# A change to a kernel

A Trainium2 kernel in Tile for eight cores. Each change is traced through the code before it is run; then its result is given, and at the end why.

## The inputs

From the reference program:

~~~python
kernel_name = 'mk_decoder_postln_d1_seqx_r8_509149'
~~~

The reference program's inputs, by name, type and shape, before any split over the cores:

~~~text
x: bfloat16 [4, 256, 256]
ctx_2048: bfloat16 [4, 256, 256]
mask_BxSxS2_ff0: bfloat16 [4, 256, 256]
L0_attn_Wqkv: bfloat16 [256, 2560]
L0_attn_Wo: bfloat16 [2048, 256]
L0_xattn_wq: bfloat16 [256, 256]
L0_xattn_bq: bfloat16 [256]
L0_xattn_wk: bfloat16 [256, 256]
L0_xattn_bk: bfloat16 [256]
L0_xattn_wv: bfloat16 [256, 256]
L0_xattn_bv: bfloat16 [256]
L0_xattn_wo: bfloat16 [256, 256]
L0_xattn_bo: bfloat16 [256]
L0_ffn_Wr: bfloat16 [16, 256]
L0_ffn_br: bfloat16 [16]
L0_ffn_W1: bfloat16 [1024, 256]
L0_ffn_W2: bfloat16 [256, 1024]
~~~

## The kernel

This version passes the check below.

~~~python
import numpy as np
import concourse.bass as bass
import concourse.tile as tile
from concourse import mybir
F32 = mybir.dt.float32
BF = mybir.dt.bfloat16
FH = mybir.dt.float16
ALU = mybir.AluOpType
ACTF = mybir.ActivationFunctionType
AX = mybir.AxisListType
MAGIC = 1536.0
NEG = -1.0e30
ORDER = ((3, 256), (0, 64), (1, 128), (2, 192))
def input_shard_spec():
    return {
        "x": (("core_a", "core_b"), None, None),
        "ctx_2048": (("core_a", "core_b"), None, None),
        "mask_BxSxS2_ff0": (("core_a", "core_b"), None, None),
    }
def _tables():
    d = 128
    inv = 1.0 / (10000.0 ** (np.arange(0, d, 2, dtype=np.float32) / d))
    ang = np.outer(np.arange(256, dtype=np.float32), inv).astype(np.float32)
    cos = np.concatenate([np.cos(ang), np.cos(ang)], axis=1).T
    sin = np.concatenate([np.sin(ang), np.sin(ang)], axis=1).T
    sgn = np.where(np.arange(128) < 64, 1.0, -1.0)[:, None].astype(np.float32)
    neg = -60000.0
    blobs = []
    for h in range(2):
        pos = 2 * np.arange(128) + h
        ms = []
        for b, n in ORDER:
            m = np.where(np.arange(n)[None, :] <= pos[b * 32:b * 32 + 32, None], 0.0, neg)
            ms.append(np.concatenate([m] * 4, axis=0))
        blobs.append(np.concatenate(ms, axis=1))
    tabh = np.stack(blobs).astype(np.float16)
    he = np.zeros((128, 2), np.float32)
    for i in range(128):
        he[i, (i // 16) % 2] = 1.0
    tabc = np.concatenate([cos, -sin * sgn, np.eye(128), he], axis=1).astype(np.float16)
    e16 = np.zeros((16, 1024), np.float16)
    for f in range(1024):
        e16[f // 64, f] = 1.0
    return np.ascontiguousarray(tabh), np.ascontiguousarray(tabc), e16
def kernel(tc, ins, outs):
    nc = tc.nc
    out = outs[0]
    tabh_np, tabc_np, e16_np = _tables()
    tabh_d = nc.inline_tensor(tabh_np, name="tabh")
    tabc_d = nc.inline_tensor(tabc_np, name="tabc")
    e16_d = nc.inline_tensor(e16_np, name="e16")
    x_d, ctx_d, mask_d = ins["x"], ins["ctx_2048"], ins["mask_BxSxS2_ff0"]
    with (
        tc.sbuf_pool(name="w", bufs=1) as wp,
        tc.sbuf_pool(name="r", bufs=4) as rp,
        tc.psum_pool(name="ps", bufs=1) as pp,
    ):
        cnt = [0]
        def W(shape, dt=FH, name=None):
            cnt[0] += 1
            return wp.tile(shape, dt, name=f"{name or 't'}_{cnt[0]}")
        NB = {"s": 3, "tp": 2, "mm": 2, "y": 1}
        class Pinned:
            def __init__(self, eng):
                self.eng = eng
            def __getattr__(self, name):
                f = getattr(self.eng, name)
                def call(*a, **k):
                    r = f(*a, **k)
                    tc.keep_in_program_order(r)
                    return r
                return call
        pe_, act, dve, pool = Pinned(nc.tensor), Pinned(nc.scalar), Pinned(nc.vector), Pinned(nc.gpsimd)
        def PS(tag, shape, dt=F32):
            cnt[0] += 1
            return pp.tile(shape, dt, name=f"{tag}_{cnt[0]}", tag=tag, bufs=NB[tag])
        cuts = (0, 16, 48, 80, 112, 128)
        evt = [W([128, 8, 256], BF, name=f"every{i}") for i in range(5)]
        evs = [evt[i][cuts[i]:cuts[i + 1]] for i in range(5)]
        wqkv_d = ins["L0_attn_Wqkv"].rearrange("(t p) n -> p t n", p=128)
        wqkv = W([128, 2, 2560], BF, name="wqkv")
        xT = W([128, 2, 256], BF, name="xT")
        nc.sync.dma_start_transpose(out=xT[:], in_=x_d[0, :, :])
        nc.scalar.dma_start(out=wqkv[:, :, 2048:2304], in_=wqkv_d[:, :, 2048:2304])
        tabc = W([128, tabc_np.shape[1]], name="tabc")
        nc.scalar.dma_start(out=tabc[:], in_=tabc_d[:, :])
        cosk, sink = tabc[:, 0:256], tabc[:, 256:512]
        ident = tabc[:, 512:640]
        nc.scalar.dma_start(out=wqkv[:, :, 0:512], in_=wqkv_d[:, :, 0:512])
        pid = nc.sync.partition_id()
        h = pid % 2
        cmask = W([128, 640], name="tabh")
        nc.sync.dma_start(out=cmask[:], in_=tabh_d[bass.ds(h, 1), :, :].rearrange("o p n -> p (o n)"))
        nc.scalar.dma_start(out=wqkv[:, :, 512:1024], in_=wqkv_d[:, :, 512:1024])
        nc.scalar.dma_start(out=wqkv[:, :, 2304:2560], in_=wqkv_d[:, :, 2304:2560])
        nc.sync.dma_start(out=wqkv[:, :, 1024:2048], in_=wqkv_d[:, :, 1024:2048])
        wo_a = W([128, 16, 256], BF, name="woa")
        nc.sync.dma_start(out=wo_a[:], in_=ins["L0_attn_Wo"].rearrange("(h p) n -> p h n", p=128))
        ctxT = W([128, 2, 256], BF, name="ctxT")
        wkT = W([128, 2, 256], BF, name="wkT")
        wvT = W([128, 2, 256], BF, name="wvT")
        w1T = W([128, 2, 1024], BF, name="w1T")
        w2T = W([128, 8, 256], BF, name="w2T")
        wrT = W([128, 2, 16], BF, name="wrT")
        nc.sync.dma_start_transpose(out=wrT[:], in_=ins["L0_ffn_Wr"][:, :])
        nc.sync.dma_start_transpose(out=ctxT[:], in_=ctx_d[0, :, :])
        nc.sync.dma_start_transpose(out=wkT[:], in_=ins["L0_xattn_wk"][:, :])
        nc.sync.dma_start_transpose(out=wvT[:], in_=ins["L0_xattn_wv"][:, :])
        nc.sync.dma_start_transpose(out=w1T[:], in_=ins["L0_ffn_W1"][:, :])
        nc.sync.dma_start_transpose(out=w2T[:], in_=ins["L0_ffn_W2"][:, :])
        maskt = W([128, 256], BF, name="maskt")
        nc.sync.dma_start(out=maskt[:].unsqueeze(1), in_=mask_d[0].rearrange("(i two) c -> i two c", two=2)[:, bass.ds(h, 1), :])
        peb = [W([128, 384], name="pe") for _ in range(4)]
        for p in range(4):
            pool.memset(peb[p][:], 0.0)
        wqn = W([128, 2, 256], BF, name="wqn")
        won = W([128, 2, 256], BF, name="won")
        bqk = W([128, 2, 2], BF, name="bqk")
        brow = W([1, 528], BF, name="brow")
        e16 = W([16, 1024], name="e16")
        pool.dma_start(out=wqn[:], in_=ins["L0_xattn_wq"].rearrange("(t p) n -> p t n", p=128))
        nc.sync.dma_start(out=bqk[:, 0, :], in_=ins["L0_xattn_bq"].rearrange("(t p) -> p t", p=128))
        nc.sync.dma_start(out=bqk[:, 1, :], in_=ins["L0_xattn_bk"].rearrange("(t p) -> p t", p=128))
        nc.sync.dma_start(out=won[:], in_=ins["L0_xattn_wo"].rearrange("(t p) n -> p t n", p=128))
        nc.sync.dma_start(out=brow[:, 0:256], in_=ins["L0_xattn_bv"].rearrange("(o n) -> o n", o=1))
        nc.sync.dma_start(out=brow[:, 256:512], in_=ins["L0_xattn_bo"].rearrange("(o n) -> o n", o=1))
        nc.sync.dma_start(out=brow[:, 512:528], in_=ins["L0_ffn_br"].rearrange("(o n) -> o n", o=1))
        nc.sync.dma_start(out=e16[:], in_=e16_d[:, :])
        ones = W([1, 128], name="ones")
        dve.memset(ones[:], 1.0)
        mhalf = W([128, 1], F32, name="mhalf")
        dve.memset(mhalf[:], -0.5)
        lnsts = W([128, 3, 9], F32, name="lnsts")
        dve.memset(lnsts[:], 0.0)
        dve.memset(lnsts[:, :, 8:9], 256 * 1e-5)
        scr = W([128, 1], F32, name="scr")
        act.activation(scr[:], mhalf[:], ACTF.Tanh)
        wz = W([128, 512], name="wz")
        dve.memset(wz[:], 0.0)
        def warm(n, rhs, lhs):
            wps = PS("mm", [128, 512])
            for _ in range(n):
                pe_.matmul(wps[:], lhsT=lhs, rhs=rhs, start=True, stop=True)
        warm(5, wz[:], wz[:, 0:128])
        def fill(n, ps, cols=512):
            for _ in range(n):
                pe_.matmul(ps[:, 0:cols], lhsT=wz[:, 0:128], rhs=wz[:, 0:cols], start=True, stop=True)
        vpid = nc.vector.partition_id()
        vh = vpid % 2
        xoT = W([128, 2, 128], BF, name="xoT")
        dve.tensor_copy(xoT[:].unsqueeze(2), xT[:].rearrange("p t (i two) -> p t two i", two=2)[:, :, bass.ds(vh, 1), :])
        csq = W([128, 2, 128], name="csq")
        tv = tabc[:, 0:512].rearrange("p (m i two) -> p m two i", m=2, two=2)
        dve.tensor_copy(csq[:, 0].unsqueeze(1), tv[:, 0, bass.ds(vh, 1), :])
        dve.tensor_scalar(csq[:, 1].unsqueeze(1), tv[:, 1, bass.ds(vh, 1), :], -1.0, None, ALU.mult)
        cosq, sinq = csq[:, 0], csq[:, 1]
        def k_mm(g):
            kp = PS("mm", [128, 2, 256])
            lo = 2048 + g * 128
            for t in range(2):
                pe_.matmul(kp[:, 0, :], lhsT=wqkv[:, t, lo:lo + 128], rhs=xT[:, t, :], start=(t == 0), stop=(t == 1))
            for s in range(2):
                for t in range(2):
                    pe_.matmul(kp[s * 64:s * 64 + 64, 1, :], lhsT=wqkv[:, t, lo + 64 - s * 64:lo + 128 - s * 64],
                               rhs=xT[:, t, :], start=(t == 0), stop=(t == 1))
            return kp
        kr = W([128, 2, 2, 256], name="kr")
        cs = tabc[:, 0:512].rearrange("p (m n) -> p m n", m=2)
        def k_rope(src, g):
            kt = W([128, 2, 256], name=f"kt{g}")
            dve.tensor_tensor(kt[:], src, cs, ALU.mult)
            return kt
        def k_add(eng, kt, g):
            eng.tensor_tensor(kr[:, 0, g], kt[:, 0], kt[:, 1], ALU.add)
            eng.tensor_tensor(kr[0:64, 1, g], kt[64:128, 0], kt[64:128, 1], ALU.add)
            eng.tensor_tensor(kr[64:128, 1, g], kt[0:64, 0], kt[0:64, 1], ALU.add)
        kp0 = k_mm(0)
        k_add(dve, k_rope(kp0[:], 0), 0)
        def wq_scale(wn, am=None):
            if am is None:
                am = W([128, 2], F32, name="wam")
                dve.tensor_reduce(am[:], wn[:], AX.X, ALU.max, apply_absolute_value=True)
            sc = W([128, 2], F32, name="wsc")
            dve.tensor_scalar(sc[:], am[:], 1.0 / 127.0, 1e-8, ALU.mult, ALU.max)
            iv = W([128, 2], F32, name="wiv")
            dve.reciprocal(iv[:], sc[:])
            return sc, iv
        def wq_clip(eng, wn, iv):
            a = W([128, 2, 256], name="wqa")
            b = W([128, 2, 256], name="wqb")
            for i in range(2):
                eng.tensor_scalar(a[:, i], wn[:, i], iv[:, i:i + 1], MAGIC, ALU.mult, ALU.add)
            for i in range(2):
                eng.tensor_scalar(b[:, i], a[:, i], MAGIC - 127.0, MAGIC + 127.0, ALU.max, ALU.min)
            return b
        qa = W([128, 4, 16, 32], name="qa")
        qb = W([128, 4, 16, 32], name="qb")
        cq = cosq.rearrange("p (b t) -> p b t", b=4).unsqueeze(1).to_broadcast([128, 4, 4, 32])
        sq = sinq.rearrange("p (b t) -> p b t", b=4).unsqueeze(1).to_broadcast([128, 4, 4, 32])
        def q_mm(c, tag):
            qps = PS(tag, [128, 4, 128])
            for j in range(4):
                hd = c * 4 + j
                for t in range(2):
                    pe_.matmul(qps[:, j, :], lhsT=wqkv[:, t, hd * 128:(hd + 1) * 128], rhs=xoT[:, t, :],
                               start=(t == 0), stop=(t == 1))
            return qps
        def q_evac(qps, c):
            qsb = W([128, 4, 128], name=f"qsb{c}")
            act.copy(qsb[:], qps[:])
            return qsb
        def q_rope(qsb, c):
            srcv = qsb[:].rearrange("p h (b t) -> p h b t", b=4)
            for q, tab in ((qa, cq), (qb, sq)):
                (pool if q is qb and c >= 1 else dve).tensor_tensor(q[:, :, c * 4:(c + 1) * 4, :].rearrange("p b h t -> p h b t"), srcv, tab, ALU.mult)
        q0 = q_mm(0, "s")
        qs0 = q_evac(q0, 0)
        q_rope(qs0, 0)
        q1 = q_mm(1, "s")
        qs1 = q_evac(q1, 1)
        kp1 = k_mm(1)
        q_rope(qs1, 1)
        kc1 = W([128, 2, 256], name="kc1")
        act.copy(kc1[:], kp1[:])
        SC = 0.08838834764831845 / 30.0
        outT = W([128, 16, 4, 32], name="outT")
        sums = W([128, 16], F32, name="sums")
        rinv = W([128, 16], F32, name="rinv")
        nmx = W([128, 16], F32, name="nmx")
        units = (((3, 0, 256), (0, 256, 64)), ((1, 0, 128), (2, 128, 192)))
        cofs = (0, 320)
        pTs = [W([128, 2, 3, 128], name="pT") for _ in range(4)]
        sp, pes, tpt = {}, {}, {}
        def S(p):
            if p > 7:
                return
            sps = sp[p] = PS("s", [128, 320])
            hq = p // 2
            for blk, lo, n in units[p % 2]:
                for m in range(2):
                    pe_.matmul(sps[:, lo:lo + n], lhsT=(qa, qb)[m][:, blk, 4 * hq:4 * hq + 4, :], rhs=kr[:, m, hq // 2, 0:n],
                               start=(m == 0), stop=(m == 1))
        def tanh(p):
            if p < 8:
                act.activation(sp[p][:], sp[p][:], ACTF.Tanh, scale=SC)
        def rowmax(p, i):
            if p > 7:
                return
            blk, lo, n = units[p % 2][i]
            co = cofs[p % 2] + lo
            k = 2 * p + i
            dve.tensor_tensor_reduce(out=sp[p][:, lo:lo + n], in0=sp[p][:, lo:lo + n], in1=cmask[:, co:co + n],
                                     scale=-30.0, scalar=3.0e38, op0=ALU.add, op1=ALU.min, accum_out=nmx[:, k:k + 1])
        def exp_(p):
            pes[p] = peb[p % 4]
            for i, (blk, lo, n) in enumerate(units[p % 2]):
                k = 2 * p + i
                act.activation(pes[p][:, lo:lo + n], sp[p][:, lo:lo + n], ACTF.Exp, scale=-1.0,
                               bias=nmx[:, k:k + 1], accum_out=sums[:, k:k + 1])
        def recip(p):
            dve.reciprocal(rinv[:, 2 * p:2 * p + 2], sums[:, 2 * p:2 * p + 2])
        def norm(p):
            for i, (blk, lo, n) in enumerate(units[p % 2]):
                k = 2 * p + i
                if p < 6:
                    pool.tensor_scalar(pes[p][:, lo:lo + n], pes[p][:, lo:lo + n], rinv[:, k:k + 1], 0.0, ALU.mult, ALU.add)
                else:
                    dve.tensor_scalar(pes[p][:, lo:lo + n], pes[p][:, lo:lo + n], rinv[:, k:k + 1], None, ALU.mult)
        chunks = (((3, 0), (3, 1), (0, 0)), ((1, 0), (2, 0), (2, 1)))
        def transp(p):
            tpt[p] = PS("tp", [128, 3, 128], FH)
            for i in range(3):
                pe_.transpose(tpt[p][:, i, :], pes[p][:, i * 128:(i + 1) * 128], ident)
        def evacP(p, cp=dve.tensor_copy):
            if p >= 0:
                cp(pTs[p // 2][:, p % 2], tpt[p][:])
        pvs = {}
        def pv(quad):
            g, pT = quad // 2, pTs[quad]
            o = pvs[quad] = PS("mm", [128, 4, 4, 32])
            for u in range(2):
                for i, (blk, kb) in enumerate(chunks[u]):
                    pe_.matmul(o[:, blk], lhsT=vsb[:, kb, g * 128:(g + 1) * 128], rhs=pT[:, u, i, :],
                               start=(kb == 0), stop=(kb == 1 or blk < 2))
        def pv_evac(quad):
            ov = outT[:, quad * 4:(quad + 1) * 4].rearrange("p h b t -> p b h t")
            (dve.tensor_copy if quad == 0 else act.copy)(ov, pvs[quad][:])
        yps = PS("y", [128, 256])
        def wo_mm(quad, i0=0, i1=4):
            for hd in range(quad * 4 + i0, quad * 4 + i1):
                pe_.matmul(yps[:], lhsT=outT[:, hd, :, :], rhs=wo_a[:, hd, :], start=(hd == 0), stop=(hd == 15))
                if hd == 0:
                    for t in range(2):
                        pe_.matmul(yps[:, t * 128:(t + 1) * 128], lhsT=xoT[:, t, :], rhs=ident, start=False, stop=False)
        S(0)
        S(1)
        tanh(0)
        kt1 = k_rope(kc1[:], 1)
        vps = PS("mm", [128, 2, 256])
        for kb in range(2):
            for t in range(2):
                pe_.matmul(vps[:, kb, :], lhsT=xT[:, t, kb * 128:(kb + 1) * 128], rhs=wqkv[:, t, 2304:2560],
                           start=(t == 0), stop=(t == 1))
        vsb = W([128, 2, 256], name="vsb")
        q2 = q_mm(2, "tp")
        rowmax(0, 0)
        rowmax(0, 1)
        S(2)
        q3 = q_mm(3, "tp")
        he = W([128, 2], F32, name="he")
        bk32 = W([128, 2], F32, name="bk32")
        for p in range(8):
            tanh(p + 1)
            if p == 0:
                act.copy(vsb[:], vps[:])
            exp_(p)
            if p == 0:
                qs2 = q_evac(q2, 2)
            if p == 1:
                qs3 = q_evac(q3, 3)
            if p < 7:
                rowmax(p + 1, 0)
                evacP(p - 2)
                rowmax(p + 1, 1)
                if p == 5:
                    pv_evac(0)
            if p == 0:
                k_add(dve, kt1, 1)
            if p == 7:
                evacP(5)
            recip(p)
            if p == 2:
                q_rope(qs3, 3)
            norm(p)
            if p == 2:
                scq, ivq = wq_scale(wqn, amq)
            if p == 0:
                q_rope(qs2, 2)
            if p == 1:
                amq = W([128, 2], F32, name="amq")
                dve.tensor_reduce(amq[:], wqn[:], AX.X, ALU.max, apply_absolute_value=True)
            if p == 2:
                pool.tensor_copy(he[:], tabc[:, 640:642])
            if p == 1:
                transp(0)
            S(p + 3)
            if p < 3:
                fill(3 if p == 0 else 2, yps, 256)
            if p == 5:
                sfill = PS("s", [128, 512])
            if p == 6:
                fill(1, sfill)
                wo_mm(0)
            if p > 1:
                transp(p - 1)
            if p in (3, 5):
                pv((p - 3) // 2)
            if p == 7:
                pv(2)
        pv_evac(1)
        pv_evac(2)
        bqw = wq_clip(pool, wqn, ivq)
        iq = W([128, 2, 256], name="iq")
        pool.tensor_scalar(iq[:], bqw[:], 1.0, -MAGIC, ALU.mult, ALU.add)
        pool.tensor_copy(bk32[:], bqk[:, 1, :])
        transp(7)
        evacP(6)
        evacP(7)
        wo_mm(1, 0, 2)
        o3 = outT[:, 12:16].rearrange("p h b t -> p b h t")
        pv3 = []
        def pv_half(u):
            o = PS("mm", [128, 2, 4, 32])
            pv3.append(o)
            for i, (blk, kb) in enumerate(chunks[u]):
                j = {0: 0, 3: 1, 1: 0, 2: 1}[blk]
                pe_.matmul(o[:, j], lhsT=vsb[:, kb, 128:256], rhs=pTs[3][:, u, i, :], start=(kb == 0), stop=(kb == 1 or blk < 2))
        pv_half(0)
        act.copy(o3[:, 0:4:3], pv3[0][:])
        wo_mm(1, 2, 3)
        pv_half(1)
        wo_mm(1, 3, 4)
        wo_mm(2)
        wam3 = W([128, 2], F32, name="wam")
        dve.tensor_reduce(wam3[:], won[:], AX.X, ALU.max, apply_absolute_value=True)
        dve.tensor_copy(o3[:, 1:3], pv3[1][:])
        sco, ivo = wq_scale(won, wam3)
        oso = W([128, 2], F32, name="oso")
        wo_mm(3)
        lnn = [0]
        def ln_stats(yp):
            st = lnsts[:, lnn[0], :]
            lnn[0] += 1
            dve.bn_stats(st[:, 0:6], yp)
            mv = W([128, 2], F32, name="lnmv")
            dve.bn_aggr(mv[:], st)
            rs = W([128, 1], F32, name="lnrs")
            pool.tensor_tensor(rs[:], mv[:, 1:2], mhalf[:], ALU.pow)
            return mv[:, 0:1], rs[:]
        def center(yp, mean):
            d = W([128, 256], F32, name="lnd")
            dve.tensor_scalar(d[:], yp, mean, None, ALU.subtract)
            return d
        def quant_apply(src, c, sc):
            a = W([128, 256], mybir.dt.int16, name="qA")
            dve.tensor_scalar(a[:], src, c, -127.0, ALU.mult, ALU.max)
            o = W([128, 256], name="qO")
            dve.tensor_scalar(o[:], a[:], 127.0, sc, ALU.min, ALU.mult)
            return o
        def tr_mm(src, n=2):
            ps = PS("tp", [128, n, 128], FH)
            for t in range(n):
                pe_.transpose(ps[:, t, :], src[:, t * 128:(t + 1) * 128], ident)
            return ps
        def tr_evac(ps):
            r = W([128, 2, 128], name="trT")
            dve.tensor_copy(r[:], ps[:])
            return r
        mean, rs1 = ln_stats(yps[:])
        d1 = center(yps[:], mean)
        am = W([128, 1], F32, name="am")
        dve.tensor_reduce(am[:], d1[:], AX.X, ALU.max, apply_absolute_value=True)
        rsE = W([128, 1], F32, name="rsE")
        pool.tensor_scalar(rsE[:], rs1, 1.0e8, 0.0, ALU.mult, ALU.add)
        ia = W([128, 1], F32, name="ia")
        dve.reciprocal(ia[:], am[:])
        amr = W([128, 1], F32, name="amr")
        pool.tensor_scalar(amr[:], am[:], rs1, 0.0, ALU.mult, ALU.add)
        sx = W([128, 1], F32, name="sx")
        pool.tensor_scalar(sx[:], amr[:], 1.0 / 127.0, 1e-8, ALU.mult, ALU.max)
        cx = W([128, 1], F32, name="cx")
        dve.tensor_scalar(cx[:], ia[:], 127.0, rsE[:], ALU.mult, ALU.min)
        xq = quant_apply(d1[:], cx[:], sx[:])
        dve.tensor_scalar(oso[:], sco[:], -MAGIC, None, ALU.mult)
        x1f = W([128, 256], F32, name="x1f")
        pool.tensor_scalar(x1f[:], d1[:], rs1, 0.0, ALU.mult, ALU.add)
        x1hi = W([128, 256], name="x1hi")
        pool.tensor_copy(x1hi[:], x1f[:])
        x1lo = W([128, 256], name="x1lo")
        pool.tensor_tensor(x1lo[:], x1f[:], x1hi[:], ALU.subtract)
        sq4 = W([128, 2], F32, name="sq4")
        bq4 = W([128, 2], F32, name="bq4")
        act.activation(sq4[:], scq[:], ACTF.Copy, scale=0.25)
        act.activation(bq4[:], bqk[:, 0, :], ACTF.Copy, scale=0.25)
        wqT = W([128, 2, 256], name="wqT")
        for t in range(2):
            ps = PS("tp", [128, 2, 128], FH)
            for oh in range(2):
                pe_.transpose(ps[:, oh, :], iq[:, oh, t * 128:(t + 1) * 128], ident)
            act.copy(wqT[:, t, :].rearrange("p (a b) -> p a b", a=2), ps[:])
        kd = W([128, 2, 2, 256], name="kd")
        bke = W([128, 2, 2], F32, name="bke")
        for j in range(2):
            act.activation(bke[:, j, :], he[:], ACTF.Copy, scale=bk32[:, j:j + 1])
        for j in range(2):
            kxp = PS("mm", [128, 256])
            for t in range(2):
                pe_.matmul(kxp[:], lhsT=wkT[:, t, j * 128:(j + 1) * 128], rhs=ctxT[:, t, :], start=(t == 0), stop=(t == 1))
            for e in range(2):
                act.activation(kd[:, j, e, :], kxp[:], ACTF.Identity, scale=he[:, e:e + 1], bias=bke[:, j, e:e + 1])
        vx = W([128, 2, 16, 17], name="vx")
        pool.memset(vx[:, :, :, 16:17], 1.0)
        for kb in range(2):
            vxp = PS("s", [128, 16, 16])
            for t in range(2):
                pe_.matmul(vxp[:], lhsT=ctxT[:, t, kb * 128:(kb + 1) * 128], rhs=wvT[:, t, :], start=(t == 0), stop=False)
            pe_.matmul(vxp[:], lhsT=ones[:], rhs=brow[:, 0:256], start=False, stop=True)
            act.copy(vx[:, kb, :, 0:16], vxp[:])
        xfill = PS("s", [128, 512])
        fill(4, xfill)
        xq_ps = tr_mm(xq)
        fill(1, xfill)
        xqT = tr_evac(xq_ps)
        qT = W([128, 2, 128], name="qT")
        for j in range(2):
            qp = PS("mm", [128, 128])
            for t in range(2):
                pe_.matmul(qp[:], lhsT=wqT[:, t, j * 128:(j + 1) * 128], rhs=xqT[:, t, :], start=(t == 0), stop=(t == 1))
            if j:
                dve.tensor_scalar(qT[:, j], qp[:], sq4[:, j:j + 1], bq4[:, j:j + 1], ALU.mult, ALU.add)
            else:
                act.activation(qT[:, j], qp[:], ACTF.Identity, scale=sq4[:, j:j + 1], bias=bq4[:, j:j + 1])
        fill(1, xfill)
        nmx2 = W([128, 16], F32, name="nmx2")
        opsb = PS("y", [128, 512])
        ops = opsb[:, 0:272].rearrange("p (h d) -> p h d", d=17)
        XACT = (1,)
        xs, xp, xt, xpt, xm = {}, {}, {}, {}, {}
        def xqk(p):
            j, r0 = p // 4, (p % 4) * 32
            if p == 0:
                xs[p] = [PS("s", [128, 256])[:] for e in range(2)]
            else:
                xt2 = PS("s", [128, 2, 256])
                xs[p] = [xt2[:, 0], xt2[:, 1]]
            if p == 0:
                for e in range(2):
                    pe_.matmul(xs[p][e], lhsT=qT[r0:r0 + 32, j], rhs=kd[r0:r0 + 32, j, e], start=True, stop=True)
            else:
                pe_.matmul(xt2[:], lhsT=qT[r0:r0 + 32, j], rhs=kd[r0:r0 + 32, j], start=True, stop=True)
        def xmax(p, e):
            k = 2 * p + e
            if e == 0:
                xm[p] = rp.tile([128, 2, 256], F32, name=f"xm{p}", tag="xm")
            dve.tensor_tensor_reduce(out=xm[p][:, e], in0=xs[p][e], in1=maskt[:], scale=-1.0, scalar=3.0e38,
                                     op0=ALU.add, op1=ALU.min, accum_out=nmx2[:, k:k + 1])
        def xevac(p):
            xpt[p] = rp.tile([128, 2, 2, 128], FH, name=f"xpt{p}", tag="xpt")
            if p in XACT:
                act.copy(xpt[p][:], xt[p][:])
            else:
                dve.tensor_copy(xpt[p][:], xt[p][:])
        ogrp = [(0, ops)]
        def osl(h0, n):
            g0, t = [g for g in ogrp if g[0] <= h0][-1]
            return t[:, h0 - g0:h0 - g0 + n, :]
        def xpv(p):
            if p in (5, 7):
                ogrp.append((2 * p, PS("tp", [128, 16, 17])))
            for e in range(2):
                hd = 2 * p + e
                for kb in range(2):
                    pe_.matmul(osl(hd, 1)[:, 0, :], lhsT=xpt[p][:, e, kb, :], rhs=vx[:, kb, hd, :], start=(kb == 0), stop=(kb == 1))
        xqk(0)
        xqk(1)
        fill(2, PS("mm", [128, 512]))
        xqk(2)
        rin2 = W([128, 16, 1], F32, name="rin2")
        hmx = W([128, 16], F32, name="hmx")
        def amh(h0, n):
            dve.reciprocal(rin2[:, h0:h0 + n], osl(h0, n)[:, :, 16:17])
            dve.tensor_reduce(hmx[:, h0:h0 + n], osl(h0, n)[:, :, 0:16], AX.X, ALU.max, apply_absolute_value=True)
        bow = wq_clip(pool, won, ivo)
        io = W([128, 2, 256], name="io")
        for i in range(2):
            pool.tensor_scalar(io[:, i], bow[:, i], sco[:, i:i + 1], oso[:, i:i + 1], ALU.mult, ALU.add)
        for i in range(5):
            pool.memset(evt[i][:, 0, 0:2], 0.0)
        for p in range(8):
            xp[p] = rp.tile([128, 2, 256], FH, name=f"xpe{p}", tag="xpe")
            for e in range(2):
                k = 2 * p + e
                xmax(p, e)
                if e == 0 and p >= 3 and p - 3 not in XACT:
                    xevac(p - 3)
                act.activation(xp[p][:, e], xm[p][:, e], ACTF.Exp, scale=-1.0, bias=nmx2[:, k:k + 1])
            if p >= 2 and p - 2 in XACT:
                xevac(p - 2)
            if p + 3 < 8:
                xqk(p + 3)
            if p == 5:
                wops = PS("s", [128, 2, 2, 128], FH)
            if p >= 3:
                xpv(p - 3)
            xt[p] = PS("tp" if p % 4 < 2 else "mm", [128, 2, 2, 128], FH)
            for e in range(2):
                for kb in range(2):
                    pe_.transpose(xt[p][:, e, kb, :], xp[p][:, e, kb * 128:(kb + 1) * 128], ident)
            if p == 5:
                for t in range(2):
                    for oh in range(2):
                        pe_.transpose(wops[:, t, oh, :], io[:, oh, t * 128:(t + 1) * 128], ident)
            for _ in range(2 if p < 4 else 1 if p < 6 else 0):
                pe_.matmul(opsb[:, 272:512], lhsT=wz[:, 0:128], rhs=wz[:, 0:240], start=True, stop=True)
        xevac(5)
        xpv(5)
        xevac(6)
        xpv(6)
        amh(0, 10)
        xevac(7)
        woT = W([128, 2, 256], name="woT")
        act.copy(woT[:].rearrange("p t (a b) -> p t a b", a=2), wops[:])
        ox = W([128, 256], F32, name="ox")
        def oxm(h0, n):
            dve.tensor_tensor(ox[:, h0 * 16:(h0 + n) * 16].rearrange("p (h d) -> p h d", d=16), osl(h0, n)[:, :, 0:16],
                              rin2[:, h0:h0 + n].to_broadcast([128, n, 16]), ALU.mult)
        amh(10, 4)
        oxm(0, 10)
        xpv(7)
        y2 = PS("mm", [128, 256])
        pe_.matmul(y2[:], lhsT=ones[:], rhs=brow[:, 256:512], start=True, stop=False)
        pe_.matmul(y2[:], lhsT=ident, rhs=x1hi[:], start=False, stop=False)
        pe_.matmul(y2[:], lhsT=ident, rhs=x1lo[:], start=False, stop=False)
        fill(4, PS("s", [128, 512]))
        act.activation(scr[:], xp[7][:, 1, 255:256], ACTF.Gelu)
        amh(14, 2)
        oxm(10, 4)
        am2 = W([128, 1], F32, name="am2")
        hms = W([128, 16], F32, name="hms")
        dve.tensor_tensor_reduce(out=hms[:], in0=hmx[:], in1=rin2[:, :, 0], scale=1.0, scalar=0.0,
                                 op0=ALU.mult, op1=ALU.max, accum_out=am2[:])
        oxm(14, 2)
        so = W([128, 1], F32, name="so")
        dve.tensor_scalar(so[:], am2[:], 1.0 / 127.0, 1e-8, ALU.mult, ALU.max)
        ioo = W([128, 1], F32, name="ioo")
        dve.reciprocal(ioo[:], so[:])
        oq = quant_apply(ox[:], ioo[:], so[:])
        oqT = tr_evac(tr_mm(oq))
        for t in range(2):
            pe_.matmul(y2[:], lhsT=oqT[:, t, :], rhs=woT[:, t, :], start=False, stop=(t == 1))
        fill(5, PS("s", [128, 512]))
        mean, rs2 = ln_stats(y2[:])
        d2 = center(y2[:], mean)
        x2hi = W([128, 256], name="x2hi")
        dve.tensor_scalar(x2hi[:], d2[:], rs2, None, ALU.mult)
        hps_ = tr_mm(x2hi)
        y3 = PS("mm", [128, 256])
        pe_.matmul(y3[:], lhsT=ident, rhs=x2hi[:], start=True, stop=False)
        x2lo = W([128, 256], name="x2lo")
        dve.scalar_tensor_tensor(x2lo[:], d2[:], rs2, x2hi[:], ALU.mult, ALU.subtract)
        x2hT = tr_evac(hps_)
        lps_ = tr_mm(x2lo)
        pe_.matmul(y3[:], lhsT=ident, rhs=x2lo[:], start=False, stop=False)
        hpss = []
        lps = PS("y", [128, 16])
        pe_.matmul(lps[:], lhsT=ones[:], rhs=brow[:, 512:528], start=True, stop=False)
        for t in range(2):
            pe_.matmul(lps[:], lhsT=x2hT[:, t, :], rhs=wrT[:, t, :], start=False, stop=False)
        def h_mm(q):
            hpss.append(PS("s" if q < 3 else "tp", [128, 2, 128]))
            for i in range(2):
                f = q * 2 + i
                for t in range(2):
                    pe_.matmul(hpss[q][:, i, :], lhsT=w1T[:, t, f * 128:(f + 1) * 128], rhs=x2hT[:, t, :],
                               start=(i == 0 and t == 0), stop=False)
        x2lT = tr_evac(lps_)
        h_mm(0)
        for t in range(2):
            pe_.matmul(lps[:], lhsT=x2lT[:, t, :], rhs=wrT[:, t, :], start=False, stop=(t == 1))
        h_mm(1)
        m8 = W([128, 8], F32, name="m8")
        dve.max(m8[:], lps[:])
        nm = W([128, 16], BF, name="nm")
        dve.tensor_scalar(nm[:], lps[:], m8[:, 3:4], NEG, ALU.is_lt, ALU.mult)
        h_mm(2)
        nmps = PS("mm", [16, 128])
        pe_.matmul(nmps[:], lhsT=nm[:], rhs=ident, start=True, stop=True)
        h_mm(3)
        nmT = W([16, 128], BF, name="nmT")
        dve.tensor_copy(nmT[:], nmps[:])
        gT = W([128, 8, 128], name="gT")
        for f in range(8):
            pe_.matmul(hpss[f // 2][:, f % 2, :], lhsT=e16[:, f * 128:(f + 1) * 128], rhs=nmT[:], start=False, stop=(f % 2 == 1))
        for f, n in ((0, 2), (2, 2), (4, 2), (6, 1), (7, 1)):
            act.activation(gT[:, f:f + n, :], hpss[f // 2][:, f % 2:f % 2 + n], ACTF.Gelu)
        for f in range(8):
            pe_.matmul(y3[:], lhsT=gT[:, f, :], rhs=w2T[:, f, :], start=False, stop=(f == 7))
        mean, rs3 = ln_stats(y3[:])
        d3 = center(y3[:], mean)
        x3 = W([128, 256], BF, name="x3")
        dve.tensor_scalar(x3[:], d3[:], rs3, None, ALU.mult)
        ov = out.rearrange("b (p two) c -> p b (two c)", two=2)
        with tc.collective(replica_groups=[list(range(8))], shared_outs=evs, sems=5) as cc:
            for i in range(5):
                cc.remote_dma_broadcast_einops(evs[i], x3[cuts[i]:cuts[i + 1], :], remote_sem=cc.sems[i], repeat="R p f -> S p R f")
            for i in range(5):
                cc.wait_inc(cc.sems[i], 16, acquire=[evs[i]])
        for i in range(5):
            (nc.sync, nc.scalar)[i % 2].dma_start(out=ov[cuts[i]:cuts[i + 1]], in_=evs[i].rearrange("p (b h) c -> p b (h c)", h=2))
~~~

## The check

Each version is built for the chip and then run in the instruction-level simulator with its race detector on. The run must end, and the outputs must be finite and agree with the reference within bounds. A version can fail by a data race, a semaphore race, a deadlock, NaN or inf, wrong values, a read of memory that it has not written, or a refusal by the build. The simulator fills memory that was never written with NaN and refuses most reads of bytes that still belong to an earlier tile. Tile gives a tile its slot at its first write; tiles of one tag take their slots in the order in which the code first writes them, while other ready work may be reordered; a deadlock over slots is found when the kernel is built.

## Change 1, to the kernel above

~~~diff
--- before.py
+++ after.py
@@ -633,14 +633,10 @@
         nm = W([128, 16], BF, name="nm")
         dve.tensor_scalar(nm[:], lps[:], m8[:, 3:4], NEG, ALU.is_lt, ALU.mult)
         h_mm(2)
-        nmps = PS("mm", [16, 128])
-        pe_.matmul(nmps[:], lhsT=nm[:], rhs=ident, start=True, stop=True)
         h_mm(3)
-        nmT = W([16, 128], BF, name="nmT")
-        dve.tensor_copy(nmT[:], nmps[:])
         gT = W([128, 8, 128], name="gT")
         for f in range(8):
-            pe_.matmul(hpss[f // 2][:, f % 2, :], lhsT=e16[:, f * 128:(f + 1) * 128], rhs=nmT[:], start=False, stop=(f % 2 == 1))
+            pe_.matmul(hpss[f // 2][:, f % 2, :], lhsT=nm[:, 2 * f:2 * f + 2].unsqueeze(2).to_broadcast([128, 2, 64]), rhs=ident, start=False, stop=(f % 2 == 1))
         for f, n in ((0, 2), (2, 2), (4, 2), (6, 1), (7, 1)):
             act.activation(gT[:, f:f + n, :], hpss[f // 2][:, f % 2:f % 2 + n], ACTF.Gelu)
         for f in range(8):
~~~

### Trace

1. The diff, in its order.
 - Hunk 1a removes `nmps`, a tag "mm" tile [16, 128], and the matmul that filled it.
 - Hunk 1b removes `nmT` [16, 128] BF and the VectorE copy from `nmps`.
 - Hunk 1c changes the eight mask matmuls. The stationary operand becomes `nm[:, 2 * f:2 * f + 2].unsqueeze(2).to_broadcast([128, 2, 64])`, the moving operand becomes `ident`, and the outputs and flags stay.
 - `e16` keeps its DMA and loses its only reader.

2. Do the values match?
 - Old: `e16[f // 64, f] = 1.0` selects, for hidden row m of block f, expert (128f+m)//64 = 2f + m//64. Its product with `nmT` is nm[token, 2f + m//64].
 - New: column m of the stationary operand is (a, b) with a = m//64, so it holds nm[:, 2f + m//64]. Contraction over 128 tokens against the identity leaves nm[t, 2f + m//64] at (m, t).
 - f=0, m=63 gives expert 0 and m=64 gives expert 1; f=3 takes experts 6 and 7; f=7 takes 14 and 15. The last slice is 14:16 of a 16-column tile, so it stays in bounds. Both forms agree.

3. Could a large number spoil other tokens in the longer contraction? `nm` is 0 or about -1e30, written by `ALU.is_lt, ALU.mult` in BF, whose exponent holds 1e30. Off-diagonal products are -1e30 times 0, a signed zero, and the diagonal product is -1e30 times 1. No infinity times zero arises. The old path made the same products when it transposed `nm`, then rounded to BF a value already in BF. Masked Gelu inputs therefore remain near -1e30, and kept ones receive zero.

4. Are shapes and dtypes legal?
 - The stationary access has 128 partitions and free dimensions [2, 64], so 128 columns; the moving access is [128, 128] and the output `hpss[f // 2][:, f % 2, :]` is [128, 128].
 - BF stationary against FH moving appeared in the removed `lhsT=nm[:], rhs=ident`. Neither operand is fp32.
 - A stationary operand with several free dimensions stands in `lhsT=outT[:, hd, :, :]`.

5. Is a step of 0 acceptable in the stationary operand? The access is partition dimension 0, then step 1 count 2, then step 0 count 64. The Trainium skill's TensorE page describes fast weight load for a column step from -1,023 to 1,024 elements, and 0 lies inside. Its SBUF page makes each later dimension an element step along the partition, which a repeat satisfies. Every 32-column chunk has one constant step, since 64 is a multiple of 32. A builder ban on repeated weights is not shown; this stays a small residue.

6. Who writes the new operands before the read? `nm` is written in full by the VectorE `tensor_scalar`, and Tile derives the TensorE wait from that access. `ident` is tabc columns 512:640, filled by its DMA and read far earlier. PE program order is h_mm(2), h_mm(3), then the eight matmuls; `nm` needs only `lps` and `m8`, whose `lps` matmuls precede h_mm(1). No cycle arises.

7. Does accumulation survive? In `h_mm`, only i=0, t=0 has `start`, clearing the bank; i=1 then overwrites its disjoint columns. Each bank q later gets f=2q and f=2q+1, both with `start=False`, so they add to set bits. Only the last has `stop=True`, as before. The group stays with one tile.

8. Do slots shift? "mm" has two buffers. After the edit `y3` is the last "mm" tile, and it takes its slot exactly as before because `nmps` came later. `hpss` takes three "s" slots and one "tp". For "tp", earlier occupants `hps_` and `lps_` are drained by `tr_evac` before h_mm(3) needs a slot. Nothing waits on the removed tile: its only reader was the removed copy, whose only readers were the rewritten matmuls.

9. Does the orphaned `e16` harm anything? Its tile is still written by `nc.sync.dma_start(out=e16[:], in_=e16_d[:, :])` and never shared, in a pool with `bufs=1` and unique names. `scr` is likewise written and never read. The kernel tail drains outstanding work. The closing collective touches `evs` and `x3` only, not `e16`.

10. Neighbours: VectorE loses one copy between `nm` and `ln_stats(y3[:])`, which still waits on the final `y3` matmul. ScalarE's Gelu reads of `hpss` still follow the mask matmuls through Tile's dependencies, which separate the engines by bank.

11. Forecast: the version should pass. The riskiest new access is the step-0 stationary read; its index 2f + m//64 matches `e16[f // 64, f] = 1.0` exactly, and its 128 columns fit the output. What remains is a possible build refusal of the repeated weight pattern.

Verdict before the run: it passes the check (chance of passing: 90 in 100).

### Result

The version was refused by the build.

~~~text
AssertionError: matmul: the stationary operand (lhsT) lowers to [[16, 128], [1, 2], [0, 64]], which must be a [K, M] pattern with exactly one free dimension (got 3 dims including the partition dim); slice or rearrange lhsT so its free dims merge (the compiler back end: "RHS AP can only have one free dimension")
~~~

## Trying a fix

The build refuses the stationary operand of the eight mask matmuls. The slice `nm[:, 2 * f:2 * f + 2]` of a 16-column tile, with `unsqueeze(2).to_broadcast([128, 2, 64])`, lowers to [16, 128], [1, 2], [0, 64]. `outT[:, hd, :, :]` merges, with 32 = 1 * 32, so it was no precedent. Hunk 1c set this off. A repair can supply 128 columns in one free dimension, each expert repeated 64 times, without restoring `nmps` and its transpose. One VectorE copy into a dense 1024-column tile does so, and the repeat stays in an elementwise input, where `cq` already has one. No other printed stationary operand has the slip.

~~~diff
--- before.py
+++ after.py
@@ -633,9 +633,11 @@
         nm = W([128, 16], BF, name="nm")
         dve.tensor_scalar(nm[:], lps[:], m8[:, 3:4], NEG, ALU.is_lt, ALU.mult)
+        nmw = W([128, 1024], BF, name="nmw")
+        dve.tensor_copy(nmw[:].rearrange("p (e r) -> p e r", r=64), nm[:].unsqueeze(2).to_broadcast([128, 16, 64]))
         h_mm(2)
         h_mm(3)
         gT = W([128, 8, 128], name="gT")
         for f in range(8):
-            pe_.matmul(hpss[f // 2][:, f % 2, :], lhsT=nm[:, 2 * f:2 * f + 2].unsqueeze(2).to_broadcast([128, 2, 64]), rhs=ident, start=False, stop=(f % 2 == 1))
+            pe_.matmul(hpss[f // 2][:, f % 2, :], lhsT=nmw[:, f * 128:(f + 1) * 128], rhs=ident, start=False, stop=(f % 2 == 1))
         for f, n in ((0, 2), (2, 2), (4, 2), (6, 1), (7, 1)):
             act.activation(gT[:, f:f + n, :], hpss[f // 2][:, f % 2:f % 2 + n], ACTF.Gelu)
~~~

The stationary operand becomes 128 adjacent columns, one free dimension. Column 128f + m holds expert 2f + m//64, so the masks match the old product. The new tile costs 2 KiB per partition, and its copy waits only on `nm`, so no cycle forms. The remaining risks are the unread `e16` tile and a fault that the refusal hid; both look small, since the accumulation flags and PSUM slots are otherwise unchanged. Chance of passing: 92 in 100.

The patched version passed the check.

The pass confirms that the dense `nmw` slices build and give the right masks; that `e16` may stay unread is shown only together with them, and the patched version was not run on a chip. The patch cures the fault. It gives up the direct read of `nm` and the saved VectorE copy: one of 1024 columns replaces the old 128-column one. The removed transpose, `nmps` and `nmT` stay out.

## Why change 1 failed

The deciding rule is the build's, stated in its message: a stationary operand is a [K, M] pattern, and the right total of columns does not replace a single free dimension. Before the change, the mask matmuls took plain 128-column slices of `e16`, and the matmul that transposed the mask took all of `nm`. Each had one unit-step free dimension.

On a chip. The build refuses this version, so no program exists and nothing reaches a chip.

The trace in hindsight. Step 4 went wrong first: it took "A stationary operand with several free dimensions stands in `lhsT=outT[:, hd, :, :]`" as a precedent. That slice shows that such dimensions may be written, not that unmerged ones may be lowered. The same merge arithmetic on the new operand would have separated the two.

Step 5 wrote down the right pattern and tested whether a step of 0 lies in range, but not whether the free dimensions merge. The fast-weight-load line cited there speaks of one column step; this operand steps by 0 within each group of 64 and by 1 from one group's base to the next. Constancy within 32-column chunks does not make one dimension. The residue named a ban on repeated weights, which is nearer the place than the cause: the message objects to the count of dimensions.

The patched version's pass bears out the index mapping of step 2 and the accumulation of step 7.

To carry over. When a change gives a matmul (not `DoubleRow`) a broadcast or rearranged stationary operand, lower it to [step, count] pairs and check that the free dimensions merge into one, which two dimensions of more than one element each do only when the outer step equals inner step times inner count. A multi-dimensional slice elsewhere is a precedent only if its strides merge in the same way.
